# A change to a kernel

A Trainium2 kernel in raw Bass for eight cores. Each change is traced through the code before it is run; then its result is given, and at the end why.

## The kernel

This version passes the check below. Parts that the changes do not touch are left out, as marked.

~~~python
import concourse.bass as bass
from concourse import mybir
from contextlib import ExitStack
CORES = 8
def bass_mqa_postln_swiglu_core(nc, x, g_norm, w_q, w_kv, w_out, g_out,
                                w_gate, w_up, w_down, s_gate, s_up, s_down, out):
    F32, F32R, I8 = mybir.dt.float32, mybir.dt.float32r, mybir.dt.int8
    ALU, ACT, AX = mybir.AluOpType, mybir.ActivationFunctionType, mybir.AxisListType
    w_gate, w_up, w_down = (w.bitcast(I8) for w in (w_gate, w_up, w_down))
    P = 128
    T, D = x.shape
    OWN = out.shape[0]
    DH = w_kv.shape[1] // 2
    H = w_q.shape[1] // DH
    INTER = w_gate.shape[1]
    assert DH == P and D == 2 * P and T == 2 * OWN
    C = D // P
    NT, HT = T // P, OWN // P
    W = 2 * OWN
    UH = NT // 2
    PAIRS = H // 2
    STEPS = 2 * UH
    UNITS = PAIRS * STEPS
    NB = 4
    AHEAD = 2
    KO = INTER // P
    NF = 4
    LAG = 4
    B = 32
    QUADS = P // B
    LN_EPS, L2_EPS, SCALE = 1e-5, 1e-12, 16.0
    Q_EPS = L2_EPS / (SCALE * SCALE)
    PASSES = ((0, 1), (1, 0), (0, 0))
    SPLIT = 3
    WHOLE = H - SPLIT
    ITEMS = WHOLE + 2 * SPLIT
    LAST = UNITS - SPLIT * UH
    FULL = UNITS - 4
    HQ = OWN // 2
    PT = HT // 2
    HALVES = 2
    AT_Q, AT_DEN_ODD, AT_Y_ODD, AT_DEN_EVEN, AT_Y_EVEN = 0, 1, 2, 4, 6
    AT_SCALE, AT_TURN, AT_MOVED, AT_QT = (1, 2), (1, 2), (4, 6), (4, 7)
    x_v = x.rearrange("(g p t) d -> g p t d", p=P, t=PT)
    wq_v = w_q.rearrange("(c p) (k n) -> k p c n", p=P, k=PAIRS)
    wo_v = w_out.rearrange("(k h p) d -> k p h d", p=P, h=2)
    out_v = out.rearrange("(g p t) d -> g t p d", p=P, t=PT)
    with ExitStack() as top:
        def sem(name):
            return top.enter_context(nc.semaphore(name))
        def sb(name, shape, dt, where=None):
            return (where or top).enter_context(nc.sbuf_tensor(name, shape, dt))
        ps_s = [top.enter_context(nc.psum_tensor(f"ps_s{i}", [P, W], F32)) for i in range(2)]
        ps_aux = top.enter_context(nc.psum_tensor("ps_aux", [P, W], F32))
        ps_out = top.enter_context(nc.psum_tensor("ps_out", [P, W], F32))
        ident = sb("ident", [P, P], F32)
        half_neg = sb("half_neg", [P, NT], F32)
        ln_eps, k_eps, q_eps = (sb(f"{n}_eps", [P, NT], F32) for n in ("ln", "k", "q"))
        silu_out = sb("silu_out", [P, 1], F32)
        stats = sb("stats", [P, NT, 6], F32)
        mv = sb("mv", [P, NT, 2], F32)
        var_eps = sb("var_eps", [P, NT], F32)
        rstd = sb("rstd", [P, NT], F32)
        sumsq = sb("sumsq", [P, NT], F32)
        sumsq_eps = sb("sumsq_eps", [P, NT], F32)
        rnorm = sb("rnorm", [P, NT], F32)
        k_sumsq = sb("k_sumsq", [P, NT], F32)
        k_sumsq_eps = sb("k_sumsq_eps", [P, NT], F32)
        k_rnorms = sb("k_rnorms", [P, NT], F32)
        g_col = sb("g_col", [P, C], F32)
        g_out_b = sb("g_out_b", [P, D], F32)
        wkv = [sb(f"wkv_{s}", [P, C, 2 * DH], F32R) for s in ("hi", "lo")]
        wq_raw = [sb(f"wq_raw{i}", [P, C, 2 * DH], F32) for i in range(2)]
        wq = [[sb(f"wq{i}_{s}", [P, C, 2 * DH], F32R) for s in ("hi", "lo")] for i in range(2)]
        wo_raw = [sb(f"wo_raw{i}", [P, 2, D], F32) for i in range(2)]
        wo = [[sb(f"wo{i}_{s}", [P, 2, D], F32R) for s in ("hi", "lo")] for i in range(2)]
        x_own = sb("x_own", [P, HT, D], F32)
        xnT = [sb(f"xnT_{s}", [P, C, T], F32R) for s in ("hi", "lo")]
        kT = [sb(f"kT_{s}", [P, T], F32R) for s in ("hi", "lo")]
        v = [sb(f"v_{s}", [P, NT, DH], F32R) for s in ("hi", "lo")]
        v32 = sb("v32", [P, NT, DH], F32)
        qT = [[sb(f"qT{i}_{s}", [P, 2, OWN], F32R) for s in ("hi", "lo")] for i in range(2)]
        sum_a, sum_b = sb("sum_a", [P, W], F32), sb("sum_b", [P, W], F32)
        fold_b = sb("fold_b", [P, OWN], F32)
        p_sum = [sb(f"p_sum{i}", [P, OWN], F32) for i in range(2)]
        den = sb("den", [P, 2, HT], F32)
        rden = sb("rden", [P, 2, HT], F32)
        oT = [[sb(f"oT{i}_{s}", [P, OWN], F32R) for s in ("hi", "lo")] for i in range(2)]
        acc_y = sb("acc_y", [P, HT, D], F32)
        q_turns = sb("q_turns", [P, 2, OWN], F32)
        qT32 = sb("qT32", [P, 2, OWN], F32)
        wi8 = [sb(f"wi8_{s}", [P, C, INTER], I8) for s in ("gate", "up")]
        wd8 = sb("wd8", [P, KO, D], I8)
        sg_col = sb("s_gate_col", [P, KO], F32)
        su_col = sb("s_up_col", [P, KO], F32)
        sd_b = sb("s_down_b", [P, D], F32)
        with ExitStack() as early:
            x_other = sb("x_other", [P, HT, D], F32, early)
            xhat = sb("xhat", [P, NT, D], F32, early)
            k32 = sb("k32", [P, NT, DH], F32, early)
            k_sq = sb("k_sq", [P, NT, DH], F32, early)
            warm = sb("warm", [P, OWN], F32R, early)
            wkv_raw = sb("wkv_raw", [P, C, 2 * DH], F32, early)
        wg = [sb(f"w_{s}", [P, C, INTER], F32R) for s in ("gate", "up")]
        wd = sb("w_down", [P, KO, D], F32R)
        with ExitStack() as attn:
            p_hi = [sb(f"p_hi{i}", [P, W], F32R, attn) for i in range(NB)]
            p_lo = [sb(f"p_lo{i}", [P, W], F32R, attn) for i in range(NB)]
            q32, q_sq = sb("q32", [P, W], F32, attn), sb("q_sq", [P, W], F32, attn)
            p32 = [sb(f"p32_{i}", [P, W], F32, attn) for i in range(NB)]
        x2 = sb("x2", [P, HT, D], F32)
        x2T = [sb(f"x2T_{s}", [P, C, OWN], F32R) for s in ("hi", "lo")]
        silu = [sb(f"silu{i}", [P, HQ], F32) for i in range(NF)]
        h32 = [sb(f"h32_{i}", [P, HQ], F32) for i in range(NF)]
        h = [sb(f"h_{s}", [P, KO, OWN], F32R) for s in ("hi", "lo")]
        y = sb("y", [P, HT, D], F32)
        const_ready, warm_ready = sem("const_ready"), sem("warm_ready")
        x_loaded = [sem(f"x_loaded{g}") for g in range(NT // PT)]
# ... lines 119 to 126 left out
        kt_mm, kt_hi, kt_lo = map(sem, ("kt_mm", "kt_hi", "kt_lo"))
        q_mm, q_squared, q_copied, q_sum, q_eps_added, q_rnorm, q_normed = map(
            sem, ("q_mm", "q_squared", "q_copied", "q_sum", "q_eps_added", "q_rnorm", "q_normed"))
        qt_mm, qt_hi, qt_lo = map(sem, ("qt_mm", "qt_hi", "qt_lo"))
        q_scaled, q_turned = map(sem, ("q_scaled", "q_turned"))
        qt_moved = [sem(f"qt_moved{hd}") for hd in range(2)]
        MOVED = 16 * QUADS
        s_mm, p_done, p_lo_done, pv_mm = map(sem, ("s_mm", "p_done", "p_lo_done", "pv_mm"))
        half_done, half_folded = map(sem, ("half_done", "half_folded"))
        a_done, p_summed = map(sem, ("a_done", "p_summed"))
        den_mm, den_sum, den_inv, ot_hi, ot_lo, y_mm, y_added = map(
            sem, ("den_mm", "den_sum", "den_inv", "ot_hi", "ot_lo", "y_mm", "y_added"))
        post_step, post_mv, post_eps, post_rstd, x2_done = map(
            sem, ("post_step", "post_mv", "post_eps", "post_rstd", "x2_done"))
# ... lines 141 to 146 left out
        CONSTS, F_DMAS, F_CASTS = 6, 6, 6
        AT_START = 15
        def item_of(n):
            if n < LAST:
                return n // UH, n % UH
            return WHOLE + (n - LAST) // 2, (n - LAST) % 2
        def columns(e):
            if e < WHOLE:
                return slice(0, OWN)
            g = (e - WHOLE) // SPLIT
            return slice(g * HQ, (g + 1) * HQ)
        def head(e):
            return e if e < WHOLE else WHOLE + (e - WHOLE) % SPLIT
        def tiles(e):
            return range(columns(e).start // P, columns(e).stop // P)
        def bank(e):
            c = columns(e)
            return slice((e % 2) * OWN + c.start, (e % 2) * OWN + c.stop)
        def units_done(e):
            return UH * (e + 1) if e < WHOLE else LAST + 2 * (e - WHOLE + 1)
        def den_ps(e):
            start = 0 if e < WHOLE else OWN
            return ps_aux[:, start:start + P * len(tiles(e))].rearrange("p (t n) -> p t n", n=P)
        def y_ps(e):
            return ps_aux if e < ITEMS - 1 else ps_out
        def half(i):
            return slice(i * HT, (i + 1) * HT)
        def part(j):
            return slice(0, HT) if j == 0 else slice(HT + (j - 1) * PT, HT + j * PT)
        def in_half(j):
            return slice(part(j).start % HT, (part(j).stop - 1) % HT + 1)
        def keys(i):
            return slice(i * OWN, (i + 1) * OWN)
        def x_tiles(g):
            return (x_own, x_other)[g // 2][:, (g % 2) * PT:(g % 2 + 1) * PT, :]
        def x_cols(g):
            return slice(g * HQ, (g + 1) * HQ)
        def xt_ps(g):
            return (ps_s[0], ps_aux)[g // 2][:, (g % 2) * OWN:(g % 2 + 1) * OWN].rearrange("p (c t) -> p c t", c=C)
        def q_step(k, hd=1):
            return hd + 1 if k == 0 else k + 2
        def q_sums(of, k, hd):
            return of[:, :] if k else of[:, :].rearrange("p (t h) -> p h t", h=2)[:, hd]
        def by_pe(k):
            return k in (0, PAIRS - 1)
        def pe_turns(k, hd):
            return hd + 1 if k == 0 else 2 + hd + 1
        def dma_turns(k):
            return k if k < PAIRS - 1 else PAIRS - 2
        def q_blocks(hd):
            return q32[:, :].rearrange("p (t h j b) -> p h j t b", h=2, t=HT, b=B)[:, hd]
        def turned(hd):
            return q_turns[:, hd, :].rearrange("p (j t b) -> p j t b", j=QUADS, t=HT)
        def moved(hd):
            return qT32[:, hd, :].rearrange("p (i t b) -> p t i b", i=QUADS, t=HT)
        def by_tile(of):
            return of.rearrange("p (t i b) -> p t i b", t=HT, i=QUADS)
        def q_units(of, k, hd):
            return (of[:, :].rearrange("p (n d) -> p n d", d=DH) if k else
                    of[:, :].rearrange("p (t h d) -> p h t d", h=2, d=DH)[:, hd])
        def down_out(t):
            return (ps_out, ps_aux)[t // PT][:, (t % PT) * OWN:(t % PT) * OWN + D]
        def x2t_ps(g):
            return (ps_s[1], ps_aux)[g][:, OWN:W].rearrange("p (c t) -> p c t", c=C)
        def gate_up_ps(u, m):
            start = (u % 2) * OWN + m * HQ
            return ps_s[(u // 2) % 2][:, start:start + HQ]
        def chunk(u):
            return divmod(u, KO)
# ... lines 216 to 236 left out
            def wq_load(k):
                sp.wait_ge(wq_lo, k - 1)
                sp.dma_start(wq_raw[k % 2][:, :, :], wq_v[k]).then_inc(wq_loaded[k % 2], 16)
            def wo_load(k):
                sp.wait_ge(wo_lo, k - 1)
                sp.dma_start(wo_raw[k % 2][:, :, :], wo_v[k]).then_inc(wo_loaded[k % 2], 16)
            def q_move(k, hd):
                sp.wait_ge(q_turned, 2 * (k - 1) + hd + 1)
                if k >= 2:
                    sp.wait_ge(qt_lo, 2 * (k - 1) + hd + 1)
                for i in range(QUADS):
                    sp.dma_start(qT32[:, hd, i * P:(i + 1) * P],
                                 q_turns[i * B:(i + 1) * B, hd, :].rearrange("a (j n) -> a j n", j=QUADS)).then_inc(qt_moved[hd], 16)
# ... lines 250 to 264 left out
        def _(pool):
# ... lines 266 to 272 left out
            def rsqrt(to, eps_to, of, eps, cols, ready, added, done, value):
                n = cols.stop - cols.start
                pool.wait_ge(ready, value)
                nc.gpsimd.tensor_tensor(eps_to[:, cols], of, eps[:, 0:n], ALU.add).then_inc(added, 1)
                pool.wait_ge(added, value)
                nc.gpsimd.tensor_tensor(to[:, cols], eps_to[:, cols], half_neg[:, 0:n], ALU.pow).then_inc(done, 1)
            def x_rstds(g):
                tiles_g = slice(g * PT, (g + 1) * PT)
                rsqrt(rstd, var_eps, mv[:, tiles_g, 1], ln_eps, tiles_g, x_mv, x_eps, x_rstd, g + 1)
            def k_rsqrt(i):
                rsqrt(k_rnorms, k_sumsq_eps, k_sumsq[:, part(i)], k_eps, part(i), k_sum, k_eps_added, k_rnorm, i + 1)
            def q_rsqrt(k, hd=1):
                pool.wait_ge(q_sum, q_step(k, hd))
                n = NT if k else HT
                nc.gpsimd.tensor_tensor(q_sums(sumsq_eps, k, hd), q_sums(sumsq, k, hd), q_eps[:, 0:n], ALU.add).then_inc(q_eps_added, 1)
                pool.wait_ge(q_eps_added, q_step(k, hd))
                nc.gpsimd.tensor_tensor(q_sums(rnorm, k, hd), q_sums(sumsq_eps, k, hd), half_neg[:, 0:n], ALU.pow).then_inc(q_rnorm, 1)
            def wq_split(k):
                pool.wait_ge(wq_hi, k + 1)
                nc.gpsimd.tensor_tensor(wq[k % 2][1][:, :, :], wq_raw[k % 2][:, :, :], wq[k % 2][0][:, :, :], ALU.subtract).then_inc(wq_lo, 1)
# ... lines 293 to 299 left out
            k_rsqrt(0)
            pool.wait_ge(q_normed, 2)
            wq_split(1)
            k_rsqrt(1)
# ... lines 304 to 306 left out
            def row_rstds(g, i):
                cols = slice(g * PT, (g + 1) * PT)
                rsqrt(rstd, var_eps, mv[:, cols, 1], ln_eps, cols, post_mv, post_eps, post_rstd, 2 * g + i + 1)
# ... lines 310 to 315 left out
        def _(act):
            def wq_split(k):
                act.wait_ge(wq_loaded[k % 2], 16 * (k // 2 + 1))
                if k >= 2:
                    act.wait_ge(q_mm, k - 1)
                act.activation(wq[k % 2][0][:, :, :], wq_raw[k % 2][:, :, :], ACT.Copy).then_inc(wq_hi, 1)
            def wo_split(k):
                act.wait_ge(wo_loaded[k % 2], 16 * (k // 2 + 1))
                if k >= 2:
                    act.wait_ge(y_mm, 2 * (k - 1))
                act.activation(wo[k % 2][0][:, :, :], wo_raw[k % 2][:, :, :], ACT.Copy).then_inc(wo_hi, 1)
            def cast(i):
                if i < 4:
                    to, of = wg[i // 2][:, i % 2, :], wi8[i // 2][:, i % 2, :]
                else:
                    to, of = (w[:, (i - 4) * (KO // 2):(i - 3) * (KO // 2), :] for w in (wd, wd8))
                act.activation(to, of, ACT.Copy).then_inc(f_cast, 1)
            def x_evac(g):
                act.wait_ge(xt_mm, g + 1)
                for c in range(C):
                    ins = act.activation(xnT[0][:, c, x_cols(g)], xt_ps(g)[:, c, :], ACT.Copy, scale=g_col[:, c:c + 1])
                ins.then_inc(xt_hi, 1)
            def kv_evac(j, ps):
                act.wait_ge(kv_mm, j + 1)
                kv = ps[:, :].rearrange("p (t n) -> p t n", n=2 * DH)[:, in_half(j)]
                act.activation(k_sq[:, part(j), :], kv[:, :, 0:DH], ACT.Square).then_inc(k_squared, 1)
                act.activation(v[0][:, part(j), :], kv[:, :, DH:2 * DH], ACT.Copy).then_inc(v_hi, 1)
            def kt_evac(i, ps):
                act.wait_ge(kt_mm, i + 1)
                act.activation(kT[0][:, keys(i)], ps, ACT.Copy).then_inc(kt_hi, 1)
            def q_evac(k, ps):
                act.wait_ge(q_mm, k + 1)
                if k >= 2:
                    act.wait_ge(q_turned, 2 * (k - 1))
                for hd in range(1 if k else 2):
                    act.activation(q_units(q_sq, k, hd), q_units(ps, k, hd), ACT.Square).then_inc(q_squared, 1)
                if by_pe(k):
                    act.activation(q32[:, :].rearrange("p (u a j) -> p u a j", a=B, j=QUADS),
                                   ps[:, :].rearrange("p (u j a) -> p u a j", a=B, j=QUADS), ACT.Copy).then_inc(q_copied, 1)
                else:
                    act.activation(q32[:, :], ps[:, :], ACT.Copy).then_inc(q_copied, 1)
            def q_scale(k, hd):
                act.wait_ge(q_rnorm, q_step(k))
                act.wait_ge(q_copied, k + 1)
                for t in range(HT):
                    u = 2 * t + hd
                    ins = act.activation(q32[:, u * DH:(u + 1) * DH], q32[:, u * DH:(u + 1) * DH], ACT.Copy, scale=rnorm[:, u:u + 1])
                ins.then_inc(q_scaled, 1)
            def qt_moved_evac(k, hd):
                act.wait_ge(qt_moved[hd], MOVED * dma_turns(k))
                act.activation(by_tile(qT[k % 2][0][:, hd, :]), moved(hd), ACT.Copy).then_inc(qt_hi, 1)
            def qt_evac(k, hd, ps):
                act.wait_ge(qt_mm, pe_turns(k, hd))
                act.activation(qT[k % 2][0][:, hd, :], ps, ACT.Copy).then_inc(qt_hi, 1)
            def exps(n):
                act.wait_ge(s_mm, n + 1)
                if n >= NB:
                    act.wait_ge(pv_mm, n + 1 - NB)
                    e, j = item_of(n - NB)
                    if e < WHOLE:
                        act.wait_ge(a_done, 3 * e + max(j, 1))
                    else:
                        act.wait_ge(half_done, e - WHOLE + 1)
                if n >= FULL:
                    act.activation(p32[n % NB][:, :], ps_s[n % 2][:, :], ACT.Exp, scale=SCALE).then_inc(p_done, 1)
                    return
                act.activation(p32[n % NB][:, :], ps_s[n % 2][:, :], ACT.Exp, scale=SCALE)
                act.activation(p_hi[n % NB][:, :], ps_s[n % 2][:, :], ACT.Exp, scale=SCALE).then_inc(p_done, 1)
            def out_split(e):
                act.wait_ge(pv_mm, units_done(e))
                if e >= 2:
                    act.wait_ge(y_mm, e - 1)
                act.activation(oT[e % 2][0][:, columns(e)], ps_out[:, bank(e)], ACT.Copy).then_inc(ot_hi, 1)
            act.dma_start(g_col[:, :], g_norm.rearrange("(c p) -> p c", p=P), allow_slow_non_contiguous=True).then_inc(g_loaded, 16)
            wq_split(0)
            act.wait_ge(g_loaded, 16)
            x_evac(0)
            x_evac(1)
            act.wait_ge(wkv_loaded, 16)
            act.activation(wkv[0][:, :, :], wkv_raw[:, :, :], ACT.Copy).then_inc(wkv_hi, 1)
            q_evac(0, ps_s[1])
            x_evac(2)
            kv_evac(0, ps_out)
            qt_evac(0, 0, ps_s[0][:, 0:OWN])
            x_evac(3)
            wq_split(1)
            kv_evac(1, ps_aux)
            qt_evac(0, 1, ps_s[1][:, OWN:W])
            kt_evac(0, ps_s[1][:, 0:OWN])
            kv_evac(2, ps_aux)
            exps(0)
            kt_evac(1, ps_out[:, OWN:W])
            exps(1)
            wo_split(0)
            for k in range(PAIRS - 2):
                for s in range(STEPS):
                    n = STEPS * k + s + AHEAD
                    if s == 0 and k >= 1:
                        out_split(2 * k - 1)
                    if s == 0 and k + 2 < PAIRS:
                        wq_split(k + 2)
                    if s == UH:
                        out_split(2 * k)
                    if s == AT_Q:
                        q_evac(k + 1, ps_aux)
                    exps(n)
                    if s == AT_MOVED[0]:
                        qt_moved_evac(k + 1, 0)
                    if s in AT_SCALE:
                        q_scale(k + 1, AT_SCALE.index(s))
                    if s == AT_MOVED[1]:
                        qt_moved_evac(k + 1, 1)
                    if s == 5:
                        wo_split(k + 1)
                    if k == 1 and s == 1:
                        act.wait_ge(f_loaded, 16 * F_DMAS)
                    if k >= 1 and s in (6, 7) and 2 * (k - 1) + s - 6 < F_CASTS:
                        cast(2 * (k - 1) + s - 6)
            k, n = PAIRS - 2, LAST - UH
            out_split(2 * k - 1)
            q_evac(k + 1, ps_aux)
            exps(n + 2)
            exps(n + 3)
            exps(LAST)
            for hd in range(2):
                qt_evac(k + 1, hd, ps_aux[:, hd * OWN:(hd + 1) * OWN])
            exps(LAST + 1)
            out_split(2 * k)
            exps(LAST + 2)
            exps(LAST + 3)
            wo_split(k + 1)
            for e in range(WHOLE, ITEMS - 2):
                out_split(e)
                for i in range(2):
                    exps(LAST + 2 * (e - WHOLE) + 4 + i)
            act.activation(silu_out[:, :], half_neg[:, 0:1], ACT.Silu)
            out_split(ITEMS - 2)
            def x2_evac(g):
                act.wait_ge(x2t_mm, g + 1)
                act.activation(x2T[0][:, :, g * HQ:(g + 1) * HQ], x2t_ps(g), ACT.Copy).then_inc(x2t_hi, 1)
            def hidden_hi(u):
                g, o = chunk(u)
                act.wait_ge(h_done, u + 1)
                act.activation(h[0][:, o, g * HQ:(g + 1) * HQ], h32[u % NF][:, :], ACT.Copy).then_inc(h_hi, 1)
            x2_evac(0)
            out_split(ITEMS - 1)
            for u in range(HALVES * KO):
                if u == KO:
                    x2_evac(1)
                    hidden_hi(u - 1)
                act.wait_ge(gu_mm, u + 1)
                if u >= NF:
                    act.wait_ge(h_done, u - NF + 1)
                act.activation(silu[u % NF][:, :], gate_up_ps(u, 0), ACT.Silu, scale=sg_col[:, u % KO:u % KO + 1]).then_inc(silu_done, 1)
                if u % KO:
                    hidden_hi(u - 1)
        @block.vector
        def _(dve):
            def x_norm(g):
                dve.wait_ge(x_loaded[g], 16)
                for t in range(PT):
                    ins = nc.vector.bn_stats(stats[:, g * PT + t, :], x_tiles(g)[:, t, :])
                ins.then_inc(x_stats, 1)
                dve.wait_ge(x_stats, g + 1)
                for t in range(g * PT, (g + 1) * PT):
                    ins = nc.vector.bn_aggr(mv[:, t, :], stats[:, t, :])
                ins.then_inc(x_mv, 1)
            def x_apply(g):
                dve.wait_ge(x_rstd, g + 1)
                for t in range(PT):
                    n = g * PT + t
                    ins = nc.vector.tensor_scalar(xhat[:, n, :], x_tiles(g)[:, t, :], mv[:, n, 0:1], rstd[:, n:n + 1],
                                                  ALU.subtract, ALU.mult)
                ins.then_inc(x_hat, 1)
            def x_split(g):
                dve.wait_ge(xt_hi, g + 1)
                for c in range(C):
                    ins = nc.vector.scalar_tensor_tensor(out=xnT[1][:, c, x_cols(g)], in0=xt_ps(g)[:, c, :],
                                                         scalar=g_col[:, c:c + 1], in1=xnT[0][:, c, x_cols(g)],
                                                         op0=ALU.mult, op1=ALU.subtract)
                ins.then_inc(xt_lo, 1)
            def k_norm_sum(i):
                dve.wait_ge(k_squared, i + 1)
                nc.vector.tensor_reduce(k_sumsq[:, part(i)], k_sq[:, part(i), :], AX.X, ALU.add).then_inc(k_sum, 1)
            def k_norm(i, ps):
                dve.wait_ge(k_rnorm, i + 1)
                dve.wait_ge(v_hi, i + 1)
                n = part(i).stop - part(i).start
                k = ps[:, :].rearrange("p (t s j a) -> p t s a j", s=2, j=QUADS, a=B)[:, in_half(i), 0]
                nc.vector.tensor_tensor(k32[:, part(i), :].rearrange("p t (a j) -> p t a j", j=QUADS), k,
                                        k_rnorms[:, part(i)].unsqueeze(2).unsqueeze(3).broadcast_to((P, n, B, QUADS)), ALU.mult).then_inc(k_normed, 1)
            def v_split(i, ps):
                dve.wait_ge(v_hi, 2 * i + 1)
                kv = ps[:, :].rearrange("p (t n) -> p t n", n=2 * DH)
                nc.vector.tensor_tensor(v[1][:, half(i), :], kv[:, :, DH:2 * DH], v[0][:, half(i), :], ALU.subtract).then_inc(v_lo, 1)
            def v_join():
                dve.wait_ge(v_lo, 2)
                nc.vector.tensor_tensor(v32[:, :, :], v[0][:, :, :], v[1][:, :, :], ALU.add).then_inc(v_joined, 1)
            def kt_split(i, ps):
                dve.wait_ge(kt_hi, i + 1)
                nc.vector.tensor_tensor(kT[1][:, keys(i)], ps, kT[0][:, keys(i)], ALU.subtract).then_inc(kt_lo, 1)
            def q_norm_sum(k, hd=1):
                dve.wait_ge(q_squared, q_step(k, hd))
                if k >= 1:
                    dve.wait_ge(q_rnorm, q_step(k - 1))
                nc.vector.tensor_reduce(q_sums(sumsq, k, hd), q_units(q_sq, k, hd), AX.X, ALU.add).then_inc(q_sum, 1)
            def q_turn(k, hd):
                dve.wait_ge(q_scaled, 2 * (k - 1) + hd + 1)
                if k >= 2:
                    dve.wait_ge(qt_moved[hd], MOVED * (k - 1))
                nc.vector.transpose(turned(hd), q_blocks(hd)).then_inc(q_turned, 1)
            def qt_moved_split(k, hd):
                dve.wait_ge(qt_hi, 2 * k + hd + 1)
                nc.vector.tensor_tensor(by_tile(qT[k % 2][1][:, hd, :]), moved(hd), by_tile(qT[k % 2][0][:, hd, :]), ALU.subtract).then_inc(qt_lo, 1)
            def q_norm(k, hd=1):
                dve.wait_ge(q_rnorm, q_step(k, hd))
                dve.wait_ge(q_copied, k + 1)
                n = NT if k else HT
                nc.vector.tensor_tensor(q_units(q32, k, hd), q_units(q32, k, hd),
                                        q_sums(rnorm, k, hd).unsqueeze(2).broadcast_to((P, n, DH)), ALU.mult).then_inc(q_normed, 1)
            def qt_split(k, hd, ps):
                dve.wait_ge(qt_hi, 2 * k + hd + 1)
                nc.vector.tensor_tensor(qT[k % 2][1][:, hd, :], ps, qT[k % 2][0][:, hd, :], ALU.subtract).then_inc(qt_lo, 1)
            def p_split(n):
                dve.wait_ge(p_done, n + 1)
                if n >= NB:
                    dve.wait_ge(pv_mm, n + 1 - NB)
                nc.vector.tensor_tensor(p_lo[n % NB][:, :], p32[n % NB][:, :], p_hi[n % NB][:, :], ALU.subtract).then_inc(p_lo_done, 1)
            def sum_first_units(e):
                if e >= 1:
                    dve.wait_ge(p_summed, e)
                nc.vector.tensor_tensor(sum_a[:, :], p32[0][:, :], p32[1][:, :], ALU.add).then_inc(a_done, 1)
            def sum_unit(e, j):
                dve.wait_ge(a_done, 3 * e + j - 1)
                nc.vector.tensor_tensor(sum_a[:, :], sum_a[:, :], p32[j][:, :], ALU.add).then_inc(a_done, 1)
            def sum_fold(e):
                dve.wait_ge(a_done, 3 * e + 3)
                if e >= 2:
                    dve.wait_ge(den_mm, e - 1)
                nc.vector.tensor_tensor(p_sum[e % 2][:, :], sum_a[:, 0:OWN], sum_a[:, OWN:W], ALU.add).then_inc(p_summed, 1)
            def wq_split(k):
                dve.wait_ge(wq_hi, k + 1)
                nc.vector.tensor_tensor(wq[k % 2][1][:, :, :], wq_raw[k % 2][:, :, :], wq[k % 2][0][:, :, :], ALU.subtract).then_inc(wq_lo, 1)
            def wo_split(k):
                dve.wait_ge(wo_hi, k + 1)
                nc.vector.tensor_tensor(wo[k % 2][1][:, :, :], wo_raw[k % 2][:, :, :], wo[k % 2][0][:, :, :], ALU.subtract).then_inc(wo_lo, 1)
            def den_inverse(e):
                dve.wait_ge(den_mm, e + 1)
                ts = tiles(e)
                nc.vector.tensor_reduce(den[:, e % 2, ts.start:ts.stop], den_ps(e), AX.X, ALU.add).then_inc(den_sum, 1)
                dve.wait_ge(den_sum, e + 1)
                nc.vector.reciprocal(rden[:, e % 2, ts.start:ts.stop], den[:, e % 2, ts.start:ts.stop]).then_inc(den_inv, 1)
            def out_split(e):
                dve.wait_ge(ot_hi, e + 1)
                nc.vector.tensor_tensor(oT[e % 2][1][:, columns(e)], ps_out[:, bank(e)], oT[e % 2][0][:, columns(e)], ALU.subtract).then_inc(ot_lo, 1)
            def y_tile(e, t):
                first = (t - tiles(e).start) * D
                ps, r = y_ps(e)[:, first:first + D], rden[:, e % 2, t:t + 1]
                if e == 0:
                    return nc.vector.tensor_scalar(acc_y[:, t, :], ps, r, None, ALU.mult)
                return nc.vector.scalar_tensor_tensor(out=acc_y[:, t, :], in0=ps, scalar=r, in1=acc_y[:, t, :], op0=ALU.mult, op1=ALU.add)
            def y_add(e):
                dve.wait_ge(y_mm, e + 1)
                dve.wait_ge(den_inv, e + 1)
                if e >= 1:
                    dve.wait_ge(y_added, e)
                for t in tiles(e):
                    ins = y_tile(e, t)
                ins.then_inc(y_added, 1)
# ... lines 585 to 598 left out
            q_norm_sum(0, 1)
            q_norm(0, 0)
            x_apply(3)
            x_split(2)
            k_norm_sum(0)
            qt_split(0, 0, ps_s[0][:, 0:OWN])
            q_norm(0, 1)
            k_norm(0, ps_out)
            x_split(3)
# ... lines 608 to 614 left out
            v_split(1, ps_aux)
            p_split(0)
            kt_split(1, ps_out[:, OWN:W])
            v_join()
            p_split(1)
            sum_first_units(0)
            wo_split(0)
            for k in range(PAIRS - 2):
                for s in range(STEPS):
# ... lines 624 to 636 left out
                    if s == AT_Y_EVEN:
                        y_add(2 * k)
                    p_split(n)
                    if s in AT_TURN:
                        q_turn(k + 1, AT_TURN.index(s))
                    if s == AT_QT[0]:
                        qt_moved_split(k + 1, 0)
                        den_inverse(2 * k)
                    if s == 0:
                        sum_unit(2 * k, 2)
                    if s == 1:
                        sum_unit(2 * k, 3)
                        sum_fold(2 * k)
                    if s == UH - 1:
                        sum_first_units(2 * k + 1)
                    if s == UH:
                        sum_unit(2 * k + 1, 2)
                    if s == UH + 1:
                        sum_unit(2 * k + 1, 3)
                        sum_fold(2 * k + 1)
                        if k + 2 < PAIRS:
                            wq_split(k + 2)
                    if s == UH + 2:
                        wo_split(k + 1)
                    if s == STEPS - 1 and k + 2 < PAIRS:
                        sum_first_units(2 * k + 2)
            steps = 0
            def rows_step(g, after, one):
                nonlocal steps
                if after:
                    dve.wait_ge(post_step, after)
                for t in range(g * PT, (g + 1) * PT):
                    ins = one(t)
                ins.then_inc(post_step, 1)
                steps += 1
                return steps
            def rows_stats(g, after):
                return rows_step(g, after, lambda t: nc.vector.bn_stats(stats[:, t, :], acc_y[:, t, :]))
            def rows_moments(g, after):
                dve.wait_ge(post_step, after)
                for t in range(g * PT, (g + 1) * PT):
                    ins = nc.vector.bn_aggr(mv[:, t, :], stats[:, t, :])
                ins.then_inc(post_mv, 1)
            def rows_centre(g):
                dve.wait_ge(post_mv, 2 * g + 1)
                dve.wait_ge(g_out_loaded, 16)
                return rows_step(g, 0, lambda t: nc.vector.scalar_tensor_tensor(
                    out=acc_y[:, t, :], in0=acc_y[:, t, :], scalar=mv[:, t, 0:1], in1=g_out_b[:, :], op0=ALU.subtract, op1=ALU.mult))
            def rows_residual(g, after):
                dve.wait_ge(post_rstd, 2 * g + 1)
                return rows_step(g, after, lambda t: nc.vector.scalar_tensor_tensor(
                    out=acc_y[:, t, :], in0=acc_y[:, t, :], scalar=rstd[:, t:t + 1], in1=x_own[:, t, :], op0=ALU.mult, op1=ALU.add))
            def rows_norm(g):
                dve.wait_ge(post_rstd, 2 * g + 2)
                for t in range(g * PT, (g + 1) * PT):
                    ins = nc.vector.tensor_scalar(x2[:, t, :], acc_y[:, t, :], mv[:, t, 0:1], rstd[:, t:t + 1], ALU.subtract, ALU.mult)
                ins.then_inc(x2_done, 1)
            def x2_split(g):
                dve.wait_ge(x2t_hi, g + 1)
                to = slice(g * HQ, (g + 1) * HQ)
                nc.vector.tensor_tensor(x2T[1][:, :, to], x2t_ps(g), x2T[0][:, :, to], ALU.subtract).then_inc(x2t_lo, 1)
            def sum_half(e):
                i = e - WHOLE
                dve.wait_ge(p_done, units_done(e))
                if i:
                    dve.wait_ge(half_folded, i)
                first = NB * (i % 2) // 2
                nc.vector.tensor_tensor(sum_b[:, :], p32[first][:, :], p32[first + 1][:, :], ALU.add).then_inc(half_done, 1)
            def fold_half(e):
                i = e - WHOLE
                dve.wait_ge(half_done, i + 1)
                dve.wait_ge(p_summed, e)
                nc.vector.tensor_tensor(fold_b[:, :], sum_b[:, 0:OWN], sum_b[:, OWN:W], ALU.add).then_inc(half_folded, 1)
                dve.wait_ge(half_folded, i + 1)
                dve.wait_ge(den_mm, e - 1)
                nc.vector.tensor_tensor(p_sum[e % 2][:, 0:HQ], fold_b[:, 0:HQ], fold_b[:, HQ:OWN], ALU.add).then_inc(p_summed, 1)
            k, n = PAIRS - 2, LAST - UH
            out_split(2 * k - 1)
            q_norm_sum(k + 1)
            p_split(n + 2)
            q_norm(k + 1)
            den_inverse(2 * k - 1)
            p_split(n + 3)
            sum_unit(2 * k, 2)
            y_add(2 * k - 1)
            sum_unit(2 * k, 3)
            p_split(LAST)
            for hd in range(2):
                qt_split(k + 1, hd, ps_aux[:, hd * OWN:(hd + 1) * OWN])
            sum_fold(2 * k)
            p_split(LAST + 1)
            sum_half(WHOLE)
            fold_half(WHOLE)
            out_split(2 * k)
            p_split(LAST + 2)
            den_inverse(2 * k)
            p_split(LAST + 3)
            sum_half(WHOLE + 1)
            out_split(WHOLE)
            y_add(2 * k)
            fold_half(WHOLE + 1)
            p_split(LAST + 4)
            den_inverse(WHOLE)
            wo_split(k + 1)
            p_split(LAST + 5)
            sum_half(WHOLE + 2)
            fold_half(WHOLE + 2)
            out_split(WHOLE + 1)
            y_add(WHOLE)
            den_inverse(WHOLE + 1)
            p_split(LAST + 6)
            p_split(LAST + 7)
            out_split(WHOLE + 2)
            y_add(WHOLE + 1)
            den_inverse(WHOLE + 2)
            sum_half(WHOLE + 3)
            fold_half(WHOLE + 3)
            y_add(WHOLE + 2)
            dve.wait_ge(y_added, WHOLE + SPLIT)
            rows_moments(0, rows_stats(0, 0))
            out_split(WHOLE + 3)
            centred = rows_centre(0)
            den_inverse(WHOLE + 3)
            summed = rows_residual(0, centred)
            rows_moments(0, rows_stats(0, summed))
            sum_half(WHOLE + 4)
            fold_half(WHOLE + 4)
            rows_norm(0)
            y_add(WHOLE + 3)
            den_inverse(WHOLE + 4)
            out_split(WHOLE + 4)
            x2_split(0)
            sum_half(WHOLE + 5)
            fold_half(WHOLE + 5)
            y_add(WHOLE + 4)
            out_split(WHOLE + 5)
            def hidden(u):
                dve.wait_ge(silu_done, u + 1)
                if u >= NF:
                    dve.wait_ge(h_lo[u - NF], 1)
                nc.vector.scalar_tensor_tensor(out=h32[u % NF][:, :], in0=gate_up_ps(u, 1), scalar=su_col[:, u % KO:u % KO + 1],
                                               in1=silu[u % NF][:, :], op0=ALU.mult, op1=ALU.mult).then_inc(h_done, 1)
            def hidden_lo(u):
                g, o = chunk(u)
                dve.wait_ge(h_hi, u + 1)
                to = slice(g * HQ, (g + 1) * HQ)
                nc.vector.tensor_tensor(h[1][:, o, to], h32[u % NF][:, :], h[0][:, o, to], ALU.subtract).then_inc(h_lo[u], 1)
            dve.wait_ge(f_loaded, 16 * F_DMAS)
            den_inverse(ITEMS - 1)
            hidden(0)
            y_add(ITEMS - 1)
            dve.wait_ge(y_added, ITEMS)
            rows_moments(1, rows_stats(1, 0))
            hidden(1)
            hidden_lo(0)
            centred = rows_centre(1)
            summed = rows_residual(1, centred)
            hidden(2)
            hidden_lo(1)
            rows_moments(1, rows_stats(1, summed))
            hidden(3)
            hidden_lo(2)
            rows_norm(1)
            hidden(4)
            hidden_lo(3)
            hidden(5)
            hidden_lo(4)
            hidden(6)
            hidden_lo(5)
            hidden(7)
            hidden_lo(6)
            x2_split(1)
            hidden_lo(7)
            def y_scale(t):
                dve.wait_ge(down_mm, t + 1)
                nc.vector.tensor_tensor(y[:, t, :], down_out(t), sd_b[:, :], ALU.mult).then_inc(y_scaled, 1)
            def y_residual(t):
                dve.wait_ge(y_scaled, t + 1)
                nc.vector.tensor_tensor(y[:, t, :], y[:, t, :], x2[:, t, :], ALU.add).then_inc(y_sum, 1)
            def y_moments(t):
                dve.wait_ge(y_sum, t + 1)
                nc.vector.bn_stats(stats[:, t, :], y[:, t, :]).then_inc(y_stats[t], 1)
                dve.wait_ge(y_stats[t], 1)
                nc.vector.bn_aggr(mv[:, t, :], stats[:, t, :]).then_inc(y_mv, 1)
            def y_norm(t):
                dve.wait_ge(y_rstd, t + 1)
                nc.vector.tensor_scalar(y[:, t, :], y[:, t, :], mv[:, t, 0:1], rstd[:, t:t + 1], ALU.subtract, ALU.mult).then_inc(y_done, 1)
            for u in range(KO, 2 * KO):
                hidden(u)
                if u == KO:
                    y_scale(0)
                    y_residual(0)
                if u == KO + 1:
                    y_moments(0)
                if u > KO:
                    hidden_lo(u - 1)
                if u == KO + 2:
                    y_scale(1)
                    y_residual(1)
                if u == KO + 3:
                    y_moments(1)
                if u in (KO + 4, KO + 5):
                    y_norm(u - KO - 4)
            for t in range(PT, HT):
                y_scale(t)
                y_residual(t)
                y_moments(t)
            for t in range(PT, HT):
                y_norm(t)
        @block.tensor
        def _(pe):
            def x_transpose(g):
                pe.wait_ge(x_hat, g + 1)
                for t in range(PT):
                    for c in range(C):
                        ins = pe.transpose(xt_ps(g)[:, c, t * P:(t + 1) * P], xhat[:, g * PT + t, c * P:(c + 1) * P], ident[:, :])
                ins.then_inc(xt_mm, 1)
            def kv_project(i, ps, ts):
                pe.wait_ge(wkv_lo, 1)
                for t in ts:
                    if t % PT == 0:
                        pe.wait_ge(xt_lo, (i * HT + t) // PT + 1)
                    for c in range(C):
                        for m, (a, w) in enumerate(PASSES):
                            ins = pe.matmul(ps[:, t * 2 * DH:(t + 1) * 2 * DH], xnT[a][:, c, (i * HT + t) * P:(i * HT + t + 1) * P],
                                            wkv[w][:, c, :], start=(c == 0 and m == 0), stop=(c == C - 1 and m == 2))
                if i == 1 or ts.stop == HT:
                    ins.then_inc(kv_mm, 1)
            def k_transpose(i, ps):
                pe.wait_ge(k_normed, 2 * i + 1)
                for t in range(HT):
                    ins = pe.transpose(ps[:, t * P:(t + 1) * P], k32[:, i * HT + t, :], ident[:, :])
                ins.then_inc(kt_mm, 1)
            def q_project(k, ps):
                pe.wait_ge(wq_lo, k + 1)
                for t in range(HT):
                    if k == 0 and t % PT == 0:
                        pe.wait_ge(xt_lo, t // PT + 1)
                    for c in range(C):
                        for m, (a, w) in enumerate(PASSES):
                            ins = pe.matmul(ps[:, t * 2 * DH:(t + 1) * 2 * DH], xnT[a][:, c, t * P:(t + 1) * P],
                                            wq[k % 2][w][:, c, :], start=(c == 0 and m == 0), stop=(c == C - 1 and m == 2))
                ins.then_inc(q_mm, 1)
            def q_transpose(k, hd, ps):
                pe.wait_ge(q_normed, hd + 1 if k == 0 else 3)
                for t in range(HT):
                    ins = pe.transpose(ps[:, t * P:(t + 1) * P], q32[:, (2 * t + hd) * DH:(2 * t + hd + 1) * DH], ident[:, :])
                ins.then_inc(qt_mm, 1)
            def scores(n):
                k, hd = divmod(head(item_of(n)[0]), 2)
                if n < LAST and n % UH == 0:
                    pe.wait_ge(qt_lo, n // UH + 1)
                if LAST <= n < LAST + 2 * SPLIT and n % 2 == 0:
                    pe.wait_ge(qt_lo, head(item_of(n)[0]) + 1)
                if n == 0:
                    pe.wait_ge(kt_lo, 1)
                if n == UH // 2:
                    pe.wait_ge(kt_lo, 2)
                if n >= 2:
                    pe.wait_ge(p_done, n - 1)
                q, per = columns(item_of(n)[0]), W // len(tiles(item_of(n)[0])) // P
                j0 = per * item_of(n)[1]
                for j in range(per):
                    for m, (a, w) in enumerate(PASSES):
                        ins = pe.matmul(ps_s[n % 2][:, j * (W // per):(j + 1) * (W // per)], kT[a][:, (j0 + j) * P:(j0 + j + 1) * P],
                                        qT[k % 2][w][:, hd, q], start=(m == 0), stop=(m == 2))
                ins.then_inc(s_mm, 1)
            def second(n):
                (e, i), q = item_of(n), bank(item_of(n)[0])
                per = W // len(tiles(e)) // P
                if n < FULL:
                    pe.wait_ge(p_lo_done, n + 1)
                else:
                    pe.wait_ge(p_done, n + 1)
                if n == FULL:
                    pe.wait_ge(v_joined, 1)
                if n in (0, UH // 2):
                    pe.wait_ge(v_lo, 1 if n == 0 else 2)
                if i == 0 and e >= 2:
                    pe.wait_ge(ot_lo, e - 1)
                for j in range(per):
                    t = per * i + j
                    if n >= FULL:
                        ins = pe.matmul(ps_out[:, q], v32[:, t, :], p32[n % NB][:, j * (W // per):(j + 1) * (W // per)],
                                        start=(t == 0), stop=(t == NT - 1))
                        continue
                    for m, (a, w) in enumerate(((1, 0), (0, 0), (0, 1))):
                        ins = pe.matmul(ps_out[:, q], v[a][:, t, :], (p_hi, p_lo)[w][n % NB][:, j * (W // per):(j + 1) * (W // per)],
                                        start=(t == 0 and m == 0), stop=(t == NT - 1 and m == 2))
                ins.then_inc(pv_mm, 1)
            def denominators(e):
                pe.wait_ge(p_summed, e + 1)
                for i in range(len(tiles(e))):
                    ins = pe.transpose(den_ps(e)[:, i], p_sum[e % 2][:, i * P:(i + 1) * P], ident[:, :])
                ins.then_inc(den_mm, 1)
            def project(e):
                pe.wait_ge(ot_lo, e + 1)
                k, hd = divmod(head(e), 2)
                pe.wait_ge(wo_lo, k + 1)
                if e < ITEMS - 1:
                    pe.wait_ge(den_inv, e + 1)
                for i, t in enumerate(tiles(e)):
                    for m, (a, w) in enumerate(PASSES):
                        ins = pe.matmul(y_ps(e)[:, i * D:(i + 1) * D], oT[e % 2][a][:, t * P:(t + 1) * P],
                                        wo[k % 2][w][:, hd, :], start=(m == 0), stop=(m == 2))
                ins.then_inc(y_mm, 1)
            def warm_up(count, ps, of):
                for n in range(count):
                    pe.matmul(ps, of[:, 0:P], of[:, 0:OWN], start=True, stop=True)
            pe.wait_ge(warm_ready, 1)
            warm_up(AT_START, ps_out[:, 0:OWN], warm)
            pe.wait_ge(const_ready, CONSTS)
            for g in range(2):
                x_transpose(g)
            q_project(0, ps_s[1])
            kv_project(0, ps_out, range(PT))
            x_transpose(2)
            kv_project(0, ps_out, range(PT, HT))
            q_transpose(0, 0, ps_s[0][:, 0:OWN])
            x_transpose(3)
            kv_project(1, ps_aux, range(PT))
            q_transpose(0, 1, ps_s[1][:, OWN:W])
            k_transpose(0, ps_s[1][:, 0:OWN])
            kv_project(1, ps_aux, range(PT, HT))
            scores(0)
# ... lines 962 to 965 left out
            for k in range(PAIRS - 2):
                for s in range(STEPS):
                    n = STEPS * k + s
                    if s == AT_Q:
                        if k >= 1:
                            pe.wait_ge(y_added, 2 * k - 1)
                        else:
                            pe.wait_ge(k_normed, 3)
                            pe.wait_ge(v_lo, 2)
# ... lines 975 to 981 left out
                    if s == AT_DEN_EVEN:
                        if k >= 1:
                            pe.wait_ge(y_added, 2 * k)
                        else:
                            pe.wait_ge(q_copied, k + 2)
                        denominators(2 * k)
# ... lines 988 to 991 left out
            def x2_transpose(g):
                pe.wait_ge(x2_done, g + 1)
                for c in range(C):
                    for t in range(PT):
                        ins = pe.transpose(x2t_ps(g)[:, c, t * P:(t + 1) * P], x2[:, g * PT + t, c * P:(c + 1) * P], ident[:, :])
                ins.then_inc(x2t_mm, 1)
            def gate_up(u):
                g, o = chunk(u)
                if o == 0:
                    pe.wait_ge(x2t_lo, g + 1)
                if u >= NF:
                    pe.wait_ge(h_done, u - NF + 1)
                for m in range(2):
                    for c in range(C):
                        for a in (1, 0):
                            ins = pe.matmul(gate_up_ps(u, m), wg[m][:, c, o * P:(o + 1) * P], x2T[a][:, c, g * HQ:(g + 1) * HQ],
                                            start=(c == 0 and a == 1), stop=(c == C - 1 and a == 0))
                ins.then_inc(gu_mm, 1)
            LAST_DOWN = (KO - 1, KO - 2)
            def down(u, tiles_of=None):
                g, o = chunk(u)
                tiles_of = tiles_of or range(g * PT, (g + 1) * PT)
                if u < 2 * KO - 1:
                    pe.wait_ge(h_lo[u], 1)
                else:
                    pe.wait_ge(h_done, u + 1)
                if u == 0:
# ... lines 1019 to 1079 left out
            second(LAST + 9)
            pe.wait_ge(p_done, UNITS)
            x2_transpose(0)
            denominators(WHOLE + 4)
# ... lines 1084 to 1107 left out
_INS = ['L0_attn_x', 'L0_attn_g_norm', 'L0_attn_Wq', 'L0_attn_Wkv', 'L0_attn_Wout', 'L0_attn_g_out', 'L0_ffn_w_gate',
        'L0_ffn_w_up', 'L0_ffn_w_down', 'L0_ffn_s_gate', 'L0_ffn_s_up', 'L0_ffn_s_down']
def kernel(**inputs):
# ... lines 1111 to 1115 left out
    for name in _INS[1:]:
        a = _np.ascontiguousarray(inputs[name])
        shared[f"in_{name}_dram"] = a.view(_np.int32) if a.dtype == _np.int8 else a
    x = _np.asarray(inputs['L0_attn_x'])
    batches, tokens, width = x.shape
# ... lines 1121 to 1123 left out
    for core in range(CORES):
# ... lines 1125 to 1129 left out
    for name in _INS:
        a = in_maps[0][f"in_{name}_dram"]
        args.append(nc.dram_tensor(f"in_{name}_dram", a.shape, _mybir.dt.from_np(a.dtype), kind="ExternalInput").ap())
    args.append(nc.dram_tensor("out_dram", (own, width), _mybir.dt.float32, kind="ExternalOutput").ap())
# ... lines 1134 to 1138 left out
~~~

## The check

Each version is built for the chip and then run in the instruction-level simulator with its race detector on. The run must end, and the outputs must be finite and agree with the reference within bounds. A version can fail by a data race, a semaphore race, a deadlock, NaN or inf, wrong values, a read of memory that it has not written, or a refusal by the build. The simulator fills memory that was never written with NaN and refuses most reads of bytes that still belong to an earlier tile.

## Change 1, to the kernel above

~~~diff
--- before.py
+++ after.py
@@ -35,7 +35,7 @@
     WHOLE = H - SPLIT
     ITEMS = WHOLE + 2 * SPLIT
     LAST = UNITS - SPLIT * UH
-    FULL = UNITS - 4
+    FULL = UNITS - 3
     HQ = OWN // 2
     PT = HT // 2
     HALVES = 2
@@ -435,7 +435,9 @@
             out_split(2 * k - 1)
             q_evac(k + 1, ps_aux)
             exps(n + 2)
+            q_scale(k + 1, 0)
             exps(n + 3)
+            q_scale(k + 1, 1)
             exps(LAST)
             for hd in range(2):
                 qt_evac(k + 1, hd, ps_aux[:, hd * OWN:(hd + 1) * OWN])
@@ -714,7 +716,6 @@
             out_split(2 * k - 1)
             q_norm_sum(k + 1)
             p_split(n + 2)
-            q_norm(k + 1)
             den_inverse(2 * k - 1)
             p_split(n + 3)
             sum_unit(2 * k, 2)
@@ -752,6 +753,7 @@
             sum_half(WHOLE + 3)
             fold_half(WHOLE + 3)
             y_add(WHOLE + 2)
+            p_split(LAST + 8)
             dve.wait_ge(y_added, WHOLE + SPLIT)
             rows_moments(0, rows_stats(0, 0))
             out_split(WHOLE + 3)
@@ -761,6 +763,7 @@
             rows_moments(0, rows_stats(0, summed))
             sum_half(WHOLE + 4)
             fold_half(WHOLE + 4)
+            dve.wait_ge(pv_mm, FULL)
             rows_norm(0)
             y_add(WHOLE + 3)
             den_inverse(WHOLE + 4)
@@ -878,7 +881,7 @@
                                             wq[k % 2][w][:, c, :], start=(c == 0 and m == 0), stop=(c == C - 1 and m == 2))
                 ins.then_inc(q_mm, 1)
             def q_transpose(k, hd, ps):
-                pe.wait_ge(q_normed, hd + 1 if k == 0 else 3)
+                pe.wait_ge(*((q_normed, hd + 1) if k == 0 else (q_scaled, 2 * (k - 1) + hd + 1)))
                 for t in range(HT):
                     ins = pe.transpose(ps[:, t * P:(t + 1) * P], q32[:, (2 * t + hd) * DH:(2 * t + hd + 1) * DH], ident[:, :])
                 ins.then_inc(qt_mm, 1)
~~~

### Trace

1. Hunks in order.
 - `FULL = UNITS - 3` moves one unit from the full-fp32 path to the split path (`p_hi`, `p_lo`, `v`).
 - ACT tail gains `q_scale(k + 1, 0)` and `q_scale(k + 1, 1)` (q32, rnorm, `q_scaled`).
 - DVE tail loses `q_norm(k + 1)` (q32, rnorm, `q_normed`).
 - DVE gains `p_split(LAST + 8)` after `y_add(WHOLE + 2)` (p_lo[0], `p_lo_done`).
 - DVE gains `dve.wait_ge(pv_mm, FULL)` before `rows_norm(0)`.
 - `q_transpose` for k > 0 waits on `q_scaled` instead of `q_normed` 3.

2. Sizes. The old splits end at LAST+7 and old FULL is UNITS-4, so SPLIT*UH = 12, UH = 4, NT = 8, OWN = 512, W = 1024. H is not printed; take H = 8 for numbers: PAIRS = 4, WHOLE = 5, LAST = 20, UNITS = 32. FULL goes 28 to 29. Unit 28 is the first of item 9; slot 28 % 4 = 0.

3. Are the split counts complete? `p_split` now covers 0..28, so `p_lo_done` reaches 29. `second(28)` waits for 29. `second(29)` waits `p_done` 30 and `v_joined` 1. The counts match.

4. Slot 0 reuse. `exps(28)` waits `pv_mm` 25, which ends PE reads of unit 24, and `half_done` 3, which is `sum_half(7)` reading p32[0]. PE's unit 24 itself waited `p_lo_done` 25, so DVE's read of p_hi[0] is finished too. `p_split(28)` waits `p_done` 29 and `pv_mm` 25 before writing p_lo[0]. Ordered.

5. Item 9 mixes both paths. per = 1024//2//128 = 4: unit 28 has t = 0..3, start at t = 0, m = 0, no stop; unit 29 has t = 4..7, start False, stop at 7. Both write ps_out columns 768:1024. The start clears bits in that bank only; item 7 (columns 512:768) is complete and read, by `pe.wait_ge(ot_lo, e - 1)` = 8. The sum continues correctly, as the Trainium skill's PSUM page gives accumulation where bits are set.

6. Overlay after `attn` closes. p_hi0..3 hold 16 KiB, p_lo 16, q32 4, q_sq 4, p32 16: 56 KiB. x2 (4 KiB) lies on p_hi[0], x2T on p_hi[1..2], silu on p_hi[3], h32 on p_lo[0], h from p_lo[1] on (KO = 8). Does x2 now overwrite live p_hi[0]? `rows_norm(0)` writes it, but `pv_mm` 29 is awaited just before, and that counts `second(28)`. `hidden(0)` writes h32 later on the same DVE queue, so p_lo[0] is dead as well. Units 25..27 are unchanged.

7. Can the new DVE wait stop for ever? `second(28)` needs `p_lo_done` 29 and `ot_lo` 8, both earlier in DVE's list. PE prints `second(LAST + 9)` before `x2_transpose(0)`, so unit 28 does not wait for x2. Denominators of item 9 come afterwards. No cycle in printed lines.

8. Can `p_split(28)` come too late? It stands behind `y_add(7)`, which waits `y_mm` 8 from `project(7)`. If PE ran `second(28)` before `project(7)`, there would be a cycle. That PE order lies in lines 1019-1079, left out. `project(7)` needs `den_inv` 8 and `ot_lo` 8, both available without unit 28, and the LayerNorm chain starting from `y_add(7)` must be complete for the transpose after unit 29; an early `project(7)` fits that. It stays an open risk.

9. q path. `q_scale(3, hd)` waits `q_rnorm` q_step(3) = 5 and `q_copied` 4. Increments of `q_rnorm`: two for k = 0, then one each for 1..3, making 5. `q_sum` 5 comes from `q_norm_sum(3)`, ahead of DVE's `p_split(18)`, behind `out_split(3)`, whose `ot_hi` ACT raised already. No loop with ACT.

10. `q_scaled`: k = 1, 2 give 4; the tail gives 5 and 6. `q_transpose(3, hd)` waits 2*2+hd+1 = 5, 6. For k = 0 it still waits 1, 2 from `q_norm(0, ·)`. Each u = 2t+hd block is multiplied by rnorm[:, u]; the `by_pe` permutation stays inside u, so values equal those of `q_norm`. Only the last of four activations increments; the Trainium skill's PSUM page calls ScalarE's queue strict FIFO, and all four write disjoint blocks. F32 operands and a [P,1] scale are legal.

11. Does `exps(19)`, before `q_scale(3, 1)`, wait on PE work behind that transpose? The transposes write ps_aux, also used by `project(3)`. `qt_split(3)` follows `y_add(3)` on DVE, so PE must do `project(3)` first and wait `y_added` 4. `y_add(3)` follows `p_split(19)`, which needs `exps(19)`. Scores 19 are therefore already issued.

12. Waits removed with `q_norm`: `q_rnorm` 5 and `q_copied` 4 on DVE. Later DVE lines touch neither q32 nor rnorm. The printed `q_normed` waits are at most 2; an omitted wait for 3 cannot be ruled out.

13. Forecast: the riskiest new access is x2 over p_hi[0], closed by `dve.wait_ge(pv_mm, FULL)`. The remaining doubt is a deadlock from PE's unprinted order around `project(7)` and `second(28)`. The printed lines point to a pass.

Verdict before the run: it passes the check (chance of passing: 77 in 100).

### Result

The version passed the check. It also gave the right result on a Trainium2 chip.

## Why change 1 passed

A near version failed with a data race:

~~~text
RaceCondition: Single-core race (core 0)
WRITE(x2) without proper synchronization with prior op READ(p_hi0) which is PE instruction #1383, but this WRITE is only synchronized with PE instructions through #1381.
Prior Instruction I-3576 :  PE Matmult out=[dt.float32@ps_out_set+768:[[1024, 128], [1, 256]]] in=[dt.float32r@p_hi0_set:[[1024, 128], [1, 256]], dt.float32r@v_hi_set:[[1024, 128], [1, 128]]] start_tensor_calc=False stop_tensor_calc=False tile_size=(128, 128) tile_position=(0, 0) 
[cut]
~~~

From that version to this one:

~~~diff
--- before.py
+++ after.py
@@ -764,4 +764,5 @@
             sum_half(WHOLE + 4)
             fold_half(WHOLE + 4)
+            dve.wait_ge(pv_mm, FULL)
             rows_norm(0)
             y_add(WHOLE + 3)
~~~

The riskiest place is `rows_norm(0)`. `x2` is allocated after the `attn` stack closes, so its 4 KiB lie on `p_hi[0]`. The code sets this layout. With `FULL = UNITS - 3`, unit LAST + 8 takes the split path, and `second` multiplies by `p_hi[0]` because the unit's slot modulo NB is 0. Under the old `FULL`, that unit read `p32[0]`, and the last reader of `p_hi[0]` was unit LAST + 4.

The added `dve.wait_ge(pv_mm, FULL)` closes the gap. `second` increments `pv_mm` on its last matmul, so the count FULL covers unit LAST + 8, and only then does DVE write `x2`.

The near version lacks just this line. Its message names WRITE(x2) against READ(p_hi0) by PE instruction #1383, while the write was synchronized only through #1381. The reader's output `ps_out_set+768` with 256 columns is item WHOLE + 4's `bank`, and its operand `v_hi` fits that item.

The deciding rule comes from the message: a write over another tensor's bytes, whose last reader is another engine, needs a wait that covers that last read. `p_split(LAST + 8)` supplies the `p_lo_done` count that the unit needs. It stands before the new wait, and the printed PE lines put `second(LAST + 9)` before `x2_transpose(0)`, so the wait does not wait on itself. The near version on a chip: not run.

The trace in hindsight. The forecast was right. Step 6 decided it, by laying `x2` on `p_hi[0]` and closing the overlap with the new wait.

Step 2 is false in "take H = 8 for numbers". The printed ACT loop reaches `cast(2)` to `cast(5)` only at k = 2 and 3 of `range(PAIRS - 2)`, so six casts need PAIRS of at least 6 and H of at least 12. The absolute unit, item and count numbers shift with it. Slots, the bank and the offsets from LAST and WHOLE stand, and `q_rnorm` still matches, since q_step(PAIRS - 1) and the increments both give PAIRS + 1.

Steps 8 and 11 leaned on PE order that is left out, and step 12 left an omitted `q_normed` wait open. The pass settles all three for the simulator.

To carry over. When a change moves one more unit onto buffers whose bytes a later tensor reuses, find the new last reader and check that the first overlay write waits for a count that includes it.
